# A change to a kernel

A Trainium2 kernel in raw Bass. Each change is traced through the code before it is run; then its result is given, and at the end why.

## The inputs

From the reference program:

~~~python
kernel_name = 'mk_adaln_attn_ffn_d1_seqx_r4_b85a25'
~~~

The reference program's inputs, by name, type and shape:

~~~text
x: float32 [64, 64, 512]
itok_B_1_198: int32 [64]
itok_B_0_6: int32 [64]
L0_cond_weights: float32 [200, 64, 64]
L0_attn_Wq: float32 [512, 512]
L0_attn_bq: float32 [512]
L0_attn_Wk: float32 [512, 256]
L0_attn_bk: float32 [256]
L0_attn_Wv: float32 [512, 256]
L0_attn_bv: float32 [256]
L0_attn_Wo: float32 [512, 512]
L0_attn_bo: float32 [512]
L0_attn_Wr: float32 [512, 16]
L0_attn_br: float32 [16]
L0_cond2_W: float32 [512, 512]
L0_cond2_A: float32 [8, 16, 512]
L0_cond2_Bm: float32 [8, 512, 16]
L0_cond2_scalings: float32 [8]
L0_ffn_gate_W_packed: int32 [4096, 256]
L0_ffn_gate_scales: float32 [4096, 16]
L0_ffn_up_W_packed: int32 [4096, 256]
L0_ffn_up_scales: float32 [4096, 16]
L0_ffn_down_W_packed: int32 [512, 2048]
L0_ffn_down_scales: float32 [512, 128]
~~~

## The kernel

This version passes the check below. Parts that the changes do not touch are left out, as marked.

~~~python
from contextlib import ExitStack
import numpy as np
import concourse.bass as bass
from concourse import mybir
F32 = mybir.dt.float32
F32R = mybir.dt.float32r
I32 = mybir.dt.int32
U32 = mybir.dt.uint32
BF16 = mybir.dt.bfloat16
ALU = mybir.AluOpType
ACT = mybir.ActivationFunctionType
AX_X = mybir.AxisListType.X
# ... lines 13 to 16 left out
TOK = 256
# ... lines 18 to 24 left out
HI, LO = 0, 1
THREE = [(HI, HI), (HI, LO), (LO, HI)]
def build(nc, a, out):
    B, C, D = a["x"].shape
    NCP = a["gate_packed"].shape[0]
    KC = D // P
    NB = TOK // C
    NP = NB // 2
    NT = B // NB
# ... lines 34 to 39 left out
    HALF = TILE // 2
    TOPK = C // 2
    MIXES = 4
    assert D == TILE and C == 64 and KC == 4 and NS == 4 and NQ == 4 and NF == 8 and NG == 8 and NCP == 16 and NT == 2 * NF
# ... lines 44 to 49 left out
    x_v = a["x"].rearrange("(t q b) c d -> t (b c) q d", q=NP, b=2)
    x1_v = out.rearrange("(t q b) c d -> t (b c) q d", q=NP, b=2)
    out_tiles = out.rearrange("(t e q b) c d -> t (b c) (e q) d", e=2, q=2, b=2)
    cond_rows = a["cond_weights"].rearrange("s c d -> (s c) d")
    with ExitStack() as ctx:
        def sem(name):
            return ctx.enter_context(nc.semaphore(name))
# ... lines 57 to 68 left out
        with ExitStack() as token_stage:
            sb = sb_in(token_stage)
            ps = ps_in(token_stage)
            wq = sb("wq", [P, 2, KC, 512], F32R)
            wk = sb("wk", [P, 2, KC, 256], F32R)
            wv = sb("wv", [P, 2, KC, 256], F32R)
            k_diagonal = sb("k_diagonal", [P, 2, NB, 2, 4, C], F32R)
            x_in = sb("x_in", [P, 2, NP, D], F32)
            wo = sb("wo", [P, 2, KC, 512], F32R)
            with ExitStack() as staging:
                w_stage = sb_in(staging)("w_stage", [P, 2, KC, 512], F32)
                wa_stage = sb_in(staging)("wa_stage", [P, KC, P], F32)
                wb_stage = sb_in(staging)("wb_stage", [P, D], F32)
                batch_rows_f = sb_in(staging)("batch_rows_f", [2 * NB, NB, P], F32)
            probs = sb("probs", [P, NP, KV_HEADS, 2, C], F32)
            probsT = sb("probsT", [P, KV_HEADS, P], F32)
            attnT = sb("attnT", [P, 2, KC, P], F32R)
            x1T = sb("x1T", [P, 2, KC, TOK], F32R)
            hs = sb("hs", [P, 2, KC, TOK], F32R)
            q_parts = sb("q_parts", [P, 2, 2, NB, 2, C], F32R)
            w2 = sb("w2", [P, 2, KC, 512], F32R)
            wr = sb("wr", [P, 2, KC, HEADS], F32R)
            wa = sb("wa", [P, 2, KC, P], F32R)
# ... lines 92 to 107 left out
            mix = sb("mix", [P, MIXES, NP, C], F32)
            mix_tile = sb("mix_tile", [P, 2, NP, 2, C], F32)
            x1 = sb("x1", [P, NP, D], F32)
# ... lines 111 to 115 left out
            rope_in = sb("rope_in", [P, 2, 2, TOK], F32)
            rope_sin = sb("rope_sin", [P, 2, TOK], F32)
            v_sb = sb("v_sb", [P, NP, KV_HEADS, HD], F32)
            row_max = sb("row_max", [P, NP, 2, KV_HEADS], F32)
            row_sum = sb("row_sum", [P, NP, 2, KV_HEADS], F32)
            row_inv = sb("row_inv", [P, NP, 2, KV_HEADS], F32)
            xa = sb("xa", [P, TOK], F32)
            z_sb = xa[0:HEADS, :]
            k_whole = sb("k_whole", [P, 2, TOK], F32R)
            xa_parts = sb("xa_parts", [P, 2, TOK], F32R)
            h_mats = sb("h_mats", [P, 2, NM + 1, P], F32)
            h_out = sb("h_out", [P, NM, 2, P], F32R)
            proj = [ps(f"proj{i}", [P, 512], F32) for i in range(2)]
            scores = [ps(f"scores{q}", [P, 2, KV_HEADS, C], F32) for q in range(NP)]
# ... lines 130 to 135 stand in the diff
            gu_slot = [sb(f"gu_slot{j}", [P, NM, 2, 256], F32R) for j in range(2)]
            first_tile = sb("h_in0", [P, NM, 2, 2, HALF], F32R)
            gu_slot += [sb(f"gu_slot{j}", [P, NM, 2, 256], F32R) for j in range(2, NS)]
            copy_p1 = sb("copy_p1", [P, HALF], F32)
            copy_p6 = sb("copy_p6", [P, HALF], F32)
            copy_p5 = sb("copy_p5", [P, HALF], F32)
            gate_val = sb("gate_val", [P, 2, 2, HALF], F32)
            up_val = sb("up_val", [P, 2, HALF], F32)
# ... lines 144 to 156 left out
        cond_row_ready = sem("cond_row_ready")
        mix_ld = [sem(f"mix_ld{n}") for n in range(MIXES)]
        raw_ld = [sem(f"raw_ld{n}") for n in range(4)]
        raw_hi, raw_lo = sem("raw_hi"), sem("raw_lo")
        mix_cleared, mix_ready = sem("mix_cleared"), sem("mix_ready")
        scores_full, pv_step = sem("scores_full"), sem("pv_step")
        x_ld = [sem("x_ld0"), sem("x_ld1")]
# ... lines 164 to 169 stand in the diff
        k_cleared, k_hi, k_lo, k_ready = sem("k_cleared"), sem("k_hi"), sem("k_lo"), sem("k_ready")
        q_hi, q_ready = sem("q_hi"), [sem("q_ready0"), sem("q_ready1")]
        scores_max, scores_used = sem("scores_max"), sem("scores_used")
        exp_done, sum_step, probs_ready = sem("exp_done"), sem("sum_step"), sem("probs_ready")
        pT_full, pT_used = sem("pT_full"), sem("pT_used")
        pv_full, pv_hi, pv_used = sem("pv_full"), sem("pv_hi"), sem("pv_used")
        turn_full, turn_hi, turn_used = sem("turn_full"), sem("turn_hi"), sem("turn_used")
# ... lines 177 to 191 left out
        acc_stored = [sem("acc_stored0"), sem("acc_stored1")]
        p1_full, p2_full, p6_full, p7_full = sem("p1_full"), sem("p2_full"), sem("p6_full"), sem("p7_full")
        p5_full, p3_full, p4_full = sem("p5_full"), sem("p3_full"), sem("p4_full")
        p1_copied, p6_copied, p5_copied = sem("p1_copied"), sem("p6_copied"), sem("p5_copied")
        gate_first, gate_second, up_first, up_second = sem("gate_first"), sem("gate_second"), sem("up_first"), sem("up_second")
        down_done, down_full, acc_added = sem("down_done"), sem("down_full"), sem("acc_added")
        sq_done, gin_done, tanh_done, gval_done = sem("sq_done"), sem("gin_done"), sem("tanh_done"), sem("gval_done")
# ... lines 199 to 206 stand in the diff
        PRIMED = 1
        AHEAD, BEHIND = "ahead", "behind"
        def uses_before(it, name):
            bank = BANK[name]
            def count(names):
                return sum(BANK[x] == bank for x in names)
            if isinstance(it, str) and it == AHEAD:
                return count(HEAD[:HEAD.index(name)])
            before = USES[:USES.index(name)]
            if isinstance(it, int) and it == 0:
                return count(HEAD) + count([x for x in before if x not in TAIL])
            start = count(HEAD) - count(TAIL)
            if isinstance(it, str) and it == BEHIND:
                return start + (NT - 1) * count(USES) + count(TAIL) + count(BODY) + count(TAIL[:TAIL.index(name)])
            if isinstance(it, int) and it == NT - 1:
                return start + it * count(USES) + count([x for x in before if x not in HEAD])
            return start + it * count(USES) + count(before)
        def full_wait(eng, it, name):
            eng.wait_ge(proj_full[BANK[name]], uses_before(it, name) + 1)
            return proj[BANK[name]]
        def evacuated(eng, it, name):
            eng.wait_ge(proj_free[BANK[name]], uses_before(it, name) + 1 + PRIMED)
# ... lines 229 to 235 left out
        def raw_views(j):
            _, parts, cols, n = RAW[j]
            if cols is None:
                return stages[n][:], parts[:, HI, :], parts[:, LO, :]
            return stages[n][:, :, 0:cols], parts[:, HI], parts[:, LO]
        EARLY = 3
        SLOTS = [2 if t < 2 else 1 for t in range(NT)]
        UNITS = [[divmod(u, 6) for u in range(sum(SLOTS[:t]), sum(SLOTS[:t + 1]))] for t in range(NT)]
# ... lines 244 to 248 left out
        DQ = 8
# ... lines 250 to 259 left out
        def _(sp):
            sp.sem_inc(x1_stored, PRIMED)
# ... lines 262 to 284 left out
            def route(it, t):
                evacuated(sp, it, "z")
# ... lines 287 to 302 left out
            def iteration(t):
# ... lines 304 to 315 left out
                evacuated(sp, t, "o0")
                passed()
                evacuated(sp, t, "o1")
# ... lines 319 to 334 left out
            route(AHEAD, 0)
# ... lines 336 to 340 left out
            evacuated(sp, NT - 2, "q3")
            weights_stored(1)
            load_gate_up(0, 0)
            sp.wait_ge(scores_full, NT * NP)
# ... lines 345 to 353 left out
            evacuated(sp, BEHIND, "h3")
# ... lines 355 to 360 left out
            sp.wait_ge(x1_stored, NT * 16 + PRIMED)
# ... lines 362 to 431 left out
        def _(pool):
# ... lines 433 to 448 left out
            def gather(t):
                if t >= MIXES:
                    pool.wait_ge(mix_ready, (t - MIXES + 1) * 2)
                for q in range(NP):
                    pair = t * NP + q
# ... lines 454 to 459 left out
            def split_store(c, n, step, src, parts, dst, order="p n u h -> p n u h"):
# ... lines 461 to 466 left out
                pool.tensor_copy(parts[:, :, HI, :], src).then_inc(w_step, 1)
                pool.wait_ge(w_step, step + 1)
                pool.tensor_tensor(parts[:, :, LO, :], src, parts[:, :, HI, :].bitcast(F32), ALU.subtract).then_inc(w_step, 1)
# ... lines 470 to 475 left out
            def scale_unit(c, k, last=False):
                row = ROW[k]
                s0 = c * WSTEPS + WSTEP[k]
                pool.wait_ge(dq_step, c * 6 * DQ + (k + 1) * DQ)
                pool.tensor_tensor(lut_v[:, row], lut_v[:, row], signed_scale[:].bitcast(F32), ALU.mult).then_inc(w_step, 1)
                if k < 3:
                    load_packed(c, k + 3)
                elif not last:
                    load_packed(c + 1, k - 3)
            def store_unit(c, k):
# ... lines 486 to 500 left out
                combine(s0 + 2, s2, s1, a11, ALU.subtract)
                split_store(c, n0 + 1, s0 + 3, lut_v[:, THIRD_ROW], w_parts[:, 1], w_scr[c, chunk, :, W_S1:W_S2 + 1])
                combine(s0 + 5, a21, a11, a21, ALU.subtract)
                split_store(c, n0 + 2, s0 + 6, lut_v[:, UP_ROW], w_parts[:, 0], w_scr[c, chunk, :, W_S3:W_A22 + 1])
                combine(s0 + 8, a12, a12, s2, ALU.subtract)
                split_store(c, n0 + 3, s0 + 9, lut_v[:, GATE_ROW, 1:2], w_parts[:, 1, 0:1], w_scr[c, chunk, :, W_S4:W_S4 + 1])
            def k_low(t):
                pool.wait_ge(k_hi, t + 1)
                pool.tensor_tensor(rope_in[:, 0], rope_in[:, 0], k_whole[:].bitcast(F32), ALU.subtract).then_inc(k_lo, 1)
            def q_low(t):
                pool.wait_ge(q_hi, t * 2 + 1)
                pool.tensor_tensor(q_parts[:, LO, 0].rearrange("p b r c -> p r b c"), rope_in[:, 1].rearrange("p r (b c) -> p r b c", c=C),
                                   q_parts[:, HI, 0].rearrange("p b r c -> p r b c").bitcast(F32), ALU.subtract).then_inc(q_ready[0], 1)
            def spread(it, t, c):
                s0 = (t * 2 + c) * 4
                m = h_mats[:, c]
                evacuated(pool, it, f"h{2 * c}")
                passed()
                evacuated(pool, it, f"h{2 * c + 1}")
                passed()
                pool.tensor_tensor(m[:, H_T1], m[:, H_B12], m[:, H_B11], ALU.subtract).then_inc(h_combined, 1)
                pool.tensor_tensor(m[:, H_T3], m[:, H_B22], m[:, H_B12], ALU.subtract).then_inc(h_combined, 1)
                pool.wait_ge(h_combined, s0 + 1)
                pool.tensor_tensor(m[:, H_T2], m[:, H_B22], m[:, H_T1], ALU.subtract).then_inc(h_combined, 1)
                pool.wait_ge(h_combined, s0 + 3)
                pool.tensor_tensor(m[:, H_T4], m[:, H_B21], m[:, H_T2], ALU.subtract).then_inc(h_combined, 1)
            def iteration(t):
                pool.wait_ge(x1_stored, t * 16 + PRIMED)
                passed()
                pool.wait_ge(turn_used, t * NP + PRIMED)
                passed()
                for q in range(NP):
                    ins = pool.tensor_tensor(x1[:, q, :], x_in[:, t % 2, q, :], bo[:], ALU.add)
                ins.then_inc(residual_ready, 1)
                if t > 0:
# ... lines 536 to 544 stand in the diff
                    store_unit(*UNITS[t][0])
                    scale_unit(*UNITS[t][1])
                if t > 0:
                    spread(t, t - 1, 1)
                if t < NT - 1:
                    q_low(t + 1)
            pool.wait_ge(const_ld, N_CONST * 16)
            pool.wait_ge(x_ld[0], 16)
# ... lines 553 to 555 left out
            q_low(0)
# ... lines 557 to 562 left out
            store_unit(*UNITS[NT - 1][-1])
            with pool.Fori(EARLY, NCP - 1) as c:
                for k in range(6):
                    scale_unit(c, k)
                    store_unit(c, k)
            for k in range(6):
                scale_unit(NCP - 1, k, last=True)
# ... lines 570 to 573 left out
        def _(pe):
            def passed():
                pe.sem_inc(pe_passed, 1)
            def ready(it, name):
                pe.wait_ge(proj_free[BANK[name]], uses_before(it, name) + PRIMED)
                return proj[BANK[name]], proj_full[BANK[name]]
            def products(out_ap, pairs, start=True, stop=True):
                for n, (lhsT, rhs) in enumerate(pairs):
                    ins = pe.matmul(out_ap, lhsT, rhs, start=(start and n == 0), stop=(stop and n == len(pairs) - 1))
                return ins
            def mixing(it, t, tt, par, chunks):
# ... lines 585 to 599 stand in the diff
                n = int(name[1])
                products(bank[:, 0:TOK], [(w[:, i, c, n * P:(n + 1) * P], hs[:, j, c, :]) for c in range(KC) for i, j in THREE]).then_inc(done, 1)
            def value(it, q):
                bank, done = ready(it, f"v{q}")
                products(bank[:, 0:256], [(hs[:, i, c, q * P:(q + 1) * P], wv[:, j, c, :]) for c in range(KC) for i, j in THREE]).then_inc(done, 1)
            def score(t, q):
                if not (isinstance(t, int) and t == 0):
                    pe.wait_ge(pT_used, (t - 1) * NP + q + 1)
# ... lines 608 to 610 left out
                for b in range(2):
                    for gc in range(2):
                        for i, j in THREE:
                            ins = pe.matmul(scores[q][:, b, 4 * gc:4 * gc + 4, :].rearrange("p g c -> p (g c)"),
# ... lines 615 to 617 left out
                ins.then_inc(scores_full, 1)
            def turn_probs(t, q):
                pe.wait_ge(probs_ready, t * NP + q + 1)
                for g in range(KV_HEADS):
                    ins = pe.transpose(pT[q][:, g, :], probs[:, q, g].rearrange("p b c -> p (b c)"), identity[:])
                ins.then_inc(pT_full, 1)
            def attend(it, t, q):
                pe.wait_ge(pT_used, t * NP + q + 1)
                pe.wait_ge(pv_used, t * NP + q + PRIMED)
                evacuated(pe, it, f"v{q}")
                passed()
                for b in range(2):
                    if b == 1:
                        pe.wait_ge(pv_step, t * NP + q + 1)
                        passed()
                    rows = slice(b * C, (b + 1) * C)
                    for g in range(KV_HEADS):
                        gc, i = g // 4, g % 4
                        ins = pe.matmul(pv[32 * i:32 * i + 32, gc, :, b, :], v_sb[rows, q, g, :], probsT[rows, g, :],
                                        start=True, stop=True, tile_position=(b * C, 32 * i))
                    ins.then_inc(pv_step if b == 0 else pv_full, 1)
            def turn_rows(it, t, q):
                evacuated(pe, it, f"o{q}")
                pe.wait_ge(turn_used, t * NP + q + PRIMED)
                for c in range(KC):
                    ins = pe.transpose(turn[:, c, :], x1[:, q, c * P:(c + 1) * P], identity[:])
                ins.then_inc(turn_full, 1)
            def out_proj(it, t, q):
                bank, done = ready(it, f"o{q}")
                pe.wait_ge(pv_used, t * NP + q + 1 + PRIMED)
                products(bank[:], [(attnT[:, i, c, :], wo[:, j, c, :]) for c in range(KC) for i, j in THREE]).then_inc(done, 1)
            def adapter_ranks(it, t):
                bank, done = ready(it, "xa")
                pe.wait_ge(turn_used, (t + 1) * NP + PRIMED)
                products(bank[:, 0:TOK], [(wa[:, i, c, :], x1T[:, j, c, :]) for c in range(KC) for i, j in THREE]).then_inc(done, 1)
            def hidden_main(it, n):
                bank, done = ready(it, f"h{n}")
                products(bank[:, 0:TOK], [(w2[:, i, c, n * P:(n + 1) * P], x1T[:, j, c, :]) for c in range(KC) for i, j in THREE], stop=False)
            def hidden_adapter(n):
                products(proj[BANK[f"h{n}"]][:, 0:TOK], [(wb[:, i, n * P:(n + 1) * P], xa_parts[:, j, :]) for i, j in THREE],
                         start=False).then_inc(proj_full[BANK[f"h{n}"]], 1)
# ... lines 659 to 661 left out
                pe.wait_ge(xa_lo, t + 1)
                hidden_adapter(0)
                hidden_adapter(1)
            def hidden_rest(it):
                for n in (2, 3):
                    hidden_main(it, n)
                    hidden_adapter(n)
            def iteration(t, par, tt_next, do_tail=True, do_head=True):
# ... lines 670 to 677 stand in the diff
                    pe.wait_ge(half, t + 1)
                score(t, 0)
                if do_tail:
                    adapter_ranks(it, t - 1)
                score(t, 1)
                if do_tail:
# ... lines 684 to 694 stand in the diff
                if do_tail:
                    hidden_rest(it)
                if not do_tail:
                    pe.wait_ge(raw_lo, SPLIT["wo"])
                out_proj(it, t, 0)
                attend(it, t, 1)
                if do_head:
                    for n in range(4):
# ... lines 703 to 713 stand in the diff
            pe.wait_ge(raw_lo, SPLIT["wq"])
            for name in ("q0", "q1", "q2", "q3"):
                project(AHEAD, name, wq)
            iteration(0, 0, 0, do_tail=False)
            pe.wait_ge(raw_lo, len(RAW))
            for t in range(1, NT - 1):
                iteration(t, t % 2, (t + 1) // 2)
            iteration(NT - 1, 1, 0, do_head=False)
# ... lines 722 to 724 left out
            def product(bank, j, par, w, h, start=True):
                pairs = [(gu_slot[j][:, w, u, c * P:(c + 1) * P], h_in[par][:, h, c, v, :]) for c in range(2) for u, v in THREE]
                for n, (lhsT, rhs) in enumerate(pairs):
                    ins = pe.matmul(bank[:, 0:HALF], lhsT, rhs, start=(start and n == 0), stop=(n == len(pairs) - 1), skip_group_check=True)
                return ins
            def down_piece(i, j, tc, first=False):
                if j == 0 and not first:
                    pe.wait_ge(acc_added, (i - 1) * NQ + tc + 1)
                for m, (u, v) in enumerate(THREE):
                    ins = pe.matmul(down[tc][:].rearrange("p (k h) -> p k h", k=2), inter_parts[:, j % 2, u, tc * P:(tc + 1) * P], d_slot[j][:, :, v, :],
                                    start=(j == 0 and m == 0), stop=(j == NS - 1 and m == 2))
                if j == NS - 1:
                    ins.then_inc(down_full, 1)
                elif tc == NQ - 1:
                    ins.then_inc(down_done, 1)
            def ffn_step(g, pair, par, j, first=False):
# ... lines 741 to 743 left out
                do_down = j >= 2 or not first
                first_down = first and j >= 2
# ... lines 746 to 748 left out
                if j >= 2 or not first:
                    pe.wait_ge(gate_second, n - 1)
                product(bank_a[j % 2], j, par, W_A11, H_B11).then_inc(p1_full, 1)
                if j >= 1 or not first:
# ... lines 753 to 761 left out
                if j >= 1 or not first:
# ... lines 763 to 779 left out
            for j in range(NS):
                if j == 2:
                    for name in ("h2", "h3"):
                        evacuated(pe, BEHIND, name)
                ffn_step(0, 0, 0, j, first=True)
# ... lines 785 to 798 left out
        def _(act):
            def split(j):
                stage, hi, lo = raw_views(j)
                act.wait_ge(raw_ld[RAW[j][3]], (len(stage_uses(j)) + 1) * 16)
                act.activation(hi, stage, ACT.Copy).then_inc(raw_hi, 1)
            def mix_diagonal(t, par):
                act.wait_ge(mix_ld[t % MIXES], (t // MIXES + 1) * NP * 16)
# ... lines 806 to 814 stand in the diff
                act.activation(z_sb, bank[0:HEADS, 0:TOK], ACT.Identity, bias=br[:, 0:1]).then_inc(proj_free[BANK["z"]], 1)
            def rope_bias(it, t, c):
                name = ROPE[c]
                bank = full_wait(act, it, name)
                bias = bk[:, c:c + 1] if c < 2 else bq[:, c - 2:c - 1]
                if c >= 4:
                    act.wait_ge(k_ready, t + 1)
                act.activation(rope_in[:, c // 2 % 2, c % 2, :], bank[:, 0:TOK], ACT.Identity, bias=bias).then_inc(proj_free[BANK[name]], 1)
            def k_high(t):
                act.wait_ge(rope_done, t * 3 + 1)
                act.activation(k_whole[:], rope_in[:, 0], ACT.Copy).then_inc(k_hi, 1)
            def k_place(t):
                act.wait_ge(k_hi, t + 1)
                for part, src in ((HI, k_whole), (LO, rope_in[:, 0])):
                    if part == LO:
                        act.wait_ge(k_lo, t + 1)
                    for i in range(4):
                        rows = slice(32 * i, 32 * i + 32)
                        ins = act.activation(k_diagonal[rows, part, :, :, i, :], src[rows].rearrange("p k (b c) -> p b k c", c=C), ACT.Copy)
                ins.then_inc(k_ready, 1)
            def q_high(t, gc):
                act.wait_ge(rope_done, t * 3 + gc + 2)
                act.activation(q_parts[:, HI, gc].rearrange("p b r c -> p r b c"), rope_in[:, 1 - gc].rearrange("p r (b c) -> p r b c", c=C),
                               ACT.Copy).then_inc(q_hi, 1)
            def exp(t, q):
                act.wait_ge(scores_used, t * NP + q + 1)
                act.activation(probs[:, q], probs[:, q], ACT.Exp, scale=ATT_SCALE).then_inc(exp_done, 1)
            def probs_turned(t, q):
                act.wait_ge(pT_full, t * NP + q + 1)
                act.activation(probsT[:], pT[q], ACT.Copy).then_inc(pT_used, 1)
            def heads_high(t, q):
                act.wait_ge(pv_full, t * NP + q + 1)
                act.activation(attnT[:, HI].rearrange("p k n -> p (k n)"), pv[:].rearrange("p g r b c -> p (g r b c)"), ACT.Copy).then_inc(pv_hi, 1)
            def rows_high(t, q):
                act.wait_ge(turn_full, t * NP + q + 1)
                act.activation(x1T[:, HI, :, q * P:(q + 1) * P], turn[:], ACT.Copy).then_inc(turn_hi, 1)
            def ranks(it):
                evacuated(act, it, "xa")
                act.activation(xa_parts[:, HI, :], xa[:], ACT.Copy).then_inc(xa_hi, 1)
            def hidden(it, t, n):
                bank = full_wait(act, it, f"h{n}")
# ... lines 856 to 859 left out
                act.activation(dst, bank[:, 0:TOK].rearrange("p (q c) -> p q c", q=NP), ACT.Copy).then_inc(proj_free[BANK[f"h{n}"]], 1)
            def hidden_high(t, c):
# ... lines 862 to 866 left out
                act.activation(h_out[:, :, HI, :], h_mats[:, c, 0:NM, :], ACT.Copy).then_inc(h_hi, 1)
            def iteration(t, par, do_tail=True, do_head=True):
                it = t
                if do_head:
                    mix_diagonal(t + 1, 1 - par)
                exp(t, 0)
                if do_tail:
                    ranks(it)
                    hidden(it, t - 1, 0)
# ... lines 876 to 885 stand in the diff
                    rope_bias(it, t + 1, 0)
                    rope_bias(it, t + 1, 1)
                probs_turned(t, 1)
                if do_tail:
                    hidden_high(t - 1, 0)
                    hidden(it, t - 1, 2)
                if do_head:
                    k_high(t + 1)
                if do_tail:
                    hidden(it, t - 1, 3)
                if do_head:
                    k_place(t + 1)
                heads_high(t, 1)
# ... lines 899 to 909 stand in the diff
            split(1)
            act.wait_ge(mix_cleared, 1)
# ... lines 912 to 918 stand in the diff
            rope_bias(AHEAD, 0, 0)
            rope_bias(AHEAD, 0, 1)
            split(5)
            act.wait_ge(k_cleared, 1)
            k_high(0)
            rope_bias(AHEAD, 0, 2)
            rope_bias(AHEAD, 0, 3)
            k_place(0)
            q_high(0, 0)
            rope_bias(AHEAD, 0, 4)
            rope_bias(AHEAD, 0, 5)
            split(6)
            q_high(0, 1)
# ... lines 932 to 935 left out
            iteration(NT - 1, 1, do_head=False)
            ranks(BEHIND)
            for n in range(KC):
# ... lines 939 to 946 left out
            def inter_high(n, b):
                act.wait_ge(inter_done, n + 1)
                act.activation(inter_parts[:, b, HI, :], inter[:].rearrange("p q c -> p (q c)"), ACT.Copy).then_inc(inter_hi, 1)
# ... lines 950 to 954 left out
            def ffn_tile(i, first=False):
                for j in range(NS):
                    b, n = j % 2, i * NS + j
                    started = j > 0 or not first
# ... lines 959 to 961 left out
                    act.activation(copy_p1[:], bank_a[b][:, 0:HALF], ACT.Copy).then_inc(p1_copied, 1)
# ... lines 963 to 967 left out
                    act.activation(copy_p6[:], bank_a[b][:, 0:HALF], ACT.Copy).then_inc(p6_copied, 1)
                    if started:
                        if j == 3 or not first:
                            parts_free(i, j)
                        inter_high(n - 1, 1 - b)
                    if first and j < 2:
# ... lines 974 to 977 left out
                    act.activation(copy_p5[:], bank_a[b][:, 0:HALF], ACT.Copy).then_inc(p5_copied, 1)
                    act.wait_ge(p3_full, n + 1)
                    act.activation(gate_val[:, b, 1, :], bank_a[b][:, 0:HALF], ACT.Copy).then_inc(gate_second, 1)
            ffn_tile(0, first=True)
# ... lines 982 to 989 left out
        def _(dve):
            for q in (*proj_free, pv_used, turn_used):
                dve.sem_inc(q, PRIMED)
# ... lines 993 to 997 left out
            def dequantise(c, k, first, last):
                b = k % 3
                base = (c * 6 + k) * DQ
                start = isinstance(c, int) and c == 0
                for o in range(first, last):
                    if o == 0:
                        dve.wait_ge(packed_ld[b], packed_count(c, k))
                        if k > 0 or not start:
                            dve.wait_ge(dq_step, base)
                        dve.tensor_scalar(magnitude[:, 0], packed[:, b, :], 0, 7, ALU.logical_shift_right, ALU.bitwise_and).then_inc(dq_step, 1)
                    elif o == 1:
                        dve.tensor_scalar(magnitude[:, 1], packed[:, b, :], 4, 7, ALU.logical_shift_right, ALU.bitwise_and).then_inc(dq_step, 1)
                    elif o == 2:
                        if k > 0:
                            dve.wait_ge(w_step, c * WSTEPS + WSTEP[k - 1] + 1)
                        elif not start:
                            dve.wait_ge(w_step, c * WSTEPS - WSTEPS + WSTEP[5] + 1)
                        dve.tensor_scalar(signed_scale[:, 0], packed[:, b, :], 28, -2 ** 31, ALU.logical_shift_left, ALU.bitwise_and).then_inc(dq_step, 1)
                    elif o == 3:
                        dve.tensor_scalar(signed_scale[:, 1], packed[:, b, :], 24, -2 ** 31, ALU.logical_shift_left, ALU.bitwise_and).then_inc(dq_step, 1)
                    elif o == 4:
                        dve.wait_ge(dq_step, base + 2)
                        dve.tensor_scalar(lut_line[:], magnitude[:], 2.0, -8.0, ALU.mult, ALU.add).then_inc(dq_step, 1)
                    elif o == 5:
                        dve.wait_ge(dq_step, base + 4)
                        dve.tensor_tensor(signed_scale[:], signed_scale[:], scales[:, b, :].bitcast(I32).unsqueeze(1).to_broadcast([P, 2, 256]),
                                          ALU.bitwise_xor).then_inc(dq_step, 1)
                    elif o == 6:
                        dve.wait_ge(dq_step, base + 5)
                        dve.scalar_tensor_tensor(lut_line[:], magnitude[:], -2.0, lut_line[:], ALU.add, ALU.max).then_inc(dq_step, 1)
                    else:
                        dve.wait_ge(dq_step, base + 7)
                        if k == 0 and not start:
                            dve.wait_ge(w_step, c * WSTEPS)
                        elif k == 1:
                            dve.wait_ge(w_step, c * WSTEPS + WSTEP[1])
                        elif k >= 4:
                            dve.wait_ge(w_step, c * WSTEPS + WSTEP[4])
                        dve.scalar_tensor_tensor(lut_v[:, ROW[k]], magnitude[:], 0.5, lut_line[:], ALU.mult, ALU.max).then_inc(dq_step, 1)
            def split(j):
                stage, hi, lo = raw_views(j)
                dve.wait_ge(raw_hi, j + 1)
# ... lines 1040 to 1049 stand in the diff
                    return buf.rearrange("p k (b c) -> p (k b) c", c=C)
                s0 = (t * 3 + n) * 3
                if not (isinstance(t, int) and t == 0 and n == 0):
                    dve.wait_ge(rope_done, t * 3 + n)
                    passed()
                for c in (2 * n, 2 * n + 1):
                    evacuated(dve, it, ROPE[c])
                    passed()
                dve.stream_shuffle(rope_sin[:], values, [(i + HD // 2) % HD for i in range(HD)]).then_inc(rope_step, 1)
                dve.wait_ge(rope_step, s0 + 1)
                dve.tensor_tensor(by_position(values), by_position(values), cos[:].unsqueeze(1).to_broadcast([P, 2 * NB, C]), ALU.mult).then_inc(rope_step, 1)
                dve.tensor_tensor(by_position(rope_sin[:]), by_position(rope_sin[:]), sin[:].unsqueeze(1).to_broadcast([P, 2 * NB, C]), ALU.mult).then_inc(rope_step, 1)
                dve.wait_ge(rope_step, s0 + 3)
                dve.tensor_tensor(values, values, rope_sin[:], ALU.add).then_inc(rope_done, 1)
            def q_low(t):
                dve.wait_ge(q_hi, t * 2 + 2)
                dve.tensor_tensor(q_parts[:, LO, 1].rearrange("p b r c -> p r b c"), rope_in[:, 0].rearrange("p r (b c) -> p r b c", c=C),
                                  q_parts[:, HI, 1].rearrange("p b r c -> p r b c").bitcast(F32), ALU.subtract).then_inc(q_ready[1], 1)
# ... lines 1068 to 1081 left out
            def value(it, q):
                bank = full_wait(dve, it, f"v{q}")
                dve.tensor_tensor(v_sb[:, q].rearrange("p g d -> p (g d)"), bank[:, 0:256], bv[:], ALU.add).then_inc(proj_free[BANK[f"v{q}"]], 1)
            def softmax_shift(t, q):
                dve.wait_ge(scores_full, t * NP + q + 1)
                dve.tensor_reduce(row_max[:, q], scores[q][:], AX_X, ALU.max).then_inc(scores_max, 1)
                dve.wait_ge(scores_max, t * NP + q + 1)
                dve.tensor_tensor(probs[:, q].rearrange("p g b c -> p b g c"), scores[q][:],
                                  row_max[:, q].unsqueeze(3).to_broadcast([P, 2, KV_HEADS, C]), ALU.subtract).then_inc(scores_used, 1)
            def softmax_sum(t, q):
                dve.wait_ge(exp_done, t * NP + q + 1)
                dve.tensor_reduce(row_sum[:, q], probs[:, q].rearrange("p g b c -> p b g c"), AX_X, ALU.add).then_inc(sum_step, 1)
                dve.wait_ge(sum_step, (t * NP + q) * 2 + 1)
                dve.reciprocal(row_inv[:, q], row_sum[:, q]).then_inc(sum_step, 1)
            def normalise(t, q):
                dve.wait_ge(sum_step, (t * NP + q) * 2 + 2)
                pr = probs[:, q].rearrange("p g b c -> p b g c")
                dve.tensor_tensor(pr, pr, row_inv[:, q].unsqueeze(3).to_broadcast([P, 2, KV_HEADS, C]), ALU.mult).then_inc(probs_ready, 1)
            def heads_low(t, q):
                dve.wait_ge(pv_hi, t * NP + q + 1)
                dve.tensor_tensor(attnT[:, LO].rearrange("p k n -> p (k n)"), pv[:].rearrange("p g r b c -> p (g r b c)"),
                                  attnT[:, HI].rearrange("p k n -> p (k n)").bitcast(F32), ALU.subtract).then_inc(pv_used, 1)
            def rows_low(t, q):
                dve.wait_ge(turn_hi, t * NP + q + 1)
                hi, lo = (x1T[:, u, :, q * P:(q + 1) * P] for u in (HI, LO))
                dve.tensor_tensor(lo, turn[:], hi.bitcast(F32), ALU.subtract).then_inc(turn_used, 1)
            def add_residual(it, t, q):
                bank = full_wait(dve, it, f"o{q}")
                if q == 0:
                    dve.wait_ge(residual_ready, t + 1)
                dve.tensor_tensor(x1[:, q, :], bank[:], x1[:, q, :], ALU.add).then_inc(proj_free[BANK[f"o{q}"]], 1)
            def mask_ranks(it, t):
                bank = full_wait(dve, it, "xa")
                dve.tensor_tensor(xa[:].rearrange("p (b c) -> p b c", c=C), bank[:, 0:TOK].rearrange("p (b c) -> p b c", c=C),
                                  adapter_mask[:, bass.ds(t * NB, NB)].unsqueeze(2).to_broadcast([P, NB, C]), ALU.mult).then_inc(proj_free[BANK["xa"]], 1)
            def ranks_low(t):
                dve.wait_ge(xa_hi, t + 1)
                dve.tensor_tensor(xa_parts[:, LO, :], xa[:], xa_parts[:, HI, :].bitcast(F32), ALU.subtract).then_inc(xa_lo, 1)
            def hidden_low(t, c):
                dve.wait_ge(h_hi, t * 2 + c + 1)
                dve.tensor_tensor(h_out[:, :, LO, :], h_mats[:, c, 0:NM, :], h_out[:, :, HI, :].bitcast(F32), ALU.subtract).then_inc(h_lo, 1)
            def iteration(t, do_tail=True, do_head=True):
                it = t
                first, second = UNITS[t][0], (UNITS[t] + [None])[1]
                value(it, 0)
                value(it, 1)
                softmax_shift(t, 0)
                dequantise(*first, 0, 4)
                if do_tail:
                    mask_ranks(it, t - 1)
                softmax_sum(t, 0)
                if do_tail:
                    ranks_low(t - 1)
# ... lines 1135 to 1147 stand in the diff
                    rope(it, t + 1, 0)
                if do_tail:
                    hidden_low(t - 1, 0)
                if second is not None:
                    dequantise(*second, 4, DQ)
                add_residual(it, t, 0)
                if do_head:
                    top_keys(t + 1)
# ... lines 1156 to 1168 stand in the diff
            dve.wait_ge(const_ld, N_CONST * 16)
            dve.tensor_copy(batch_rows[:], batch_rows_f[:])
            dve.tensor_scalar(adapter_mask[:], adapter_of[:], columns[:, 1:2], adapter_scale[:, 0:1],
                              ALU.is_equal, ALU.mult).then_inc(const_made, 1)
            mixed(0, range(KC))
            split(4)
            rope(AHEAD, 0, 0)
            split(5)
            rope(AHEAD, 0, 1)
            top_keys(0)
            rope(AHEAD, 0, 2)
            split(6)
            q_low(0)
            split(7)
            iteration(0, do_tail=False)
            for t in range(1, NT - 1):
                iteration(t)
            iteration(NT - 1, do_head=False)
# ... lines 1187 to 1205 left out
            def inter_low(n, b):
                dve.wait_ge(inter_hi, n + 1)
                dve.tensor_tensor(inter_parts[:, b, LO, :], inter[:].rearrange("p q c -> p (q c)"), inter_parts[:, b, HI, :].bitcast(F32), ALU.subtract) \
# ... lines 1209 to 1220 left out
            def ffn_tile(pair, par, first=False, block_c=None, turn=0):
                i = pair * 2 + par
                o = turn * PER_TILE
                def dequantised(o, count):
                    if block_c is not None:
                        dequantise(block_c, o // DQ, o % DQ, o % DQ + count)
                    return o + count
                for j in range(NS):
                    b, n = j % 2, i * NS + j
                    started = j > 0 or not first
# ... lines 1231 to 1236 left out
                    if j == 2 and not first:
# ... lines 1238 to 1241 left out
                    if first and j < 2:
                        hidden_low(NT - 1, j)
                    up_from_s3(n)
                    if j == 1 and not first:
                        add_down(i - 1, 1 - par, pair + par, (0, 1))
                    o = dequantised(o, OPS[j][1])
            def four_tiles(quarter, block_c=None, first=False):
                for r in range(4):
                    ffn_tile(quarter * 2 + r // 2, r % 2, first=(first and r == 0), block_c=block_c, turn=r)
            assert 4 * PER_TILE == 6 * DQ
            four_tiles(0, block_c=EARLY, first=True)
# ... lines 1253 to 1270 left out
def kernel(**inputs):
# ... lines 1272 to 1278 left out
    B, C, D = x.shape
    MLP = get("L0_ffn_gate_W_packed").shape[0]
    NCP = MLP // 256
    NB = TOK // C
# ... lines 1283 to 1343 left out
~~~

## The check

Each version is built for the chip and then run in the instruction-level simulator with its race detector on. The run must end, and the outputs must be finite and agree with the reference within bounds. A version can fail by a data race, a semaphore race, a deadlock, NaN or inf, wrong values, a read of memory that it has not written, or a refusal by the build. The simulator fills memory that was never written with NaN and refuses most reads of bytes that still belong to an earlier tile. The race detector takes semaphore waits and drains, with what follows from them, as order. Queue order serves between TensorE's matmuls and transposes, except in the row-tile case below; on another engine it does not order a compute instruction's write after an earlier compute instruction's read, whatever the distance. It also counts as data races, when nothing orders them, two engines on one PSUM bank and 32-partition quadrant, reads included; two matmuls from different row tiles of one tiling mode into one bank and quadrant; and two Pool instructions in which different Q7 cores both read or both write the same 16 partitions, the cores being counted from each operand's start partition. A wait on an engine's compute instruction covers its earlier compute instructions. Most reads of SBUF or PSUM bytes last written under another tensor's name are refused, padding included.

## Change 1, to the kernel above

~~~diff
--- before.py
+++ after.py
@@ -130,6 +130,7 @@
             pT = [bank[:].rearrange("p b (h e) c -> p (b h) (e c)", e=2) for bank in scores]
             pv = ps("pv", [P, 2, 2, 2, C], F32)
             turn = ps("turn", [P, KC, P], F32)
+            hs_bank = turn[:].rearrange("p k n -> p (k n)")
         with ExitStack() as ffn_stage:
             sb = sb_in(ffn_stage)
             ps = ps_in(ffn_stage)
@@ -164,6 +165,7 @@
         proj_full = [sem("proj_full0"), sem("proj_full1")]
         proj_free = [sem("proj_free0"), sem("proj_free1")]
         hs_hi = sem("hs_hi")
+        mix_full, mix_used = sem("mix_full"), sem("mix_used")
         z_stored, z_ld = sem("z_stored"), sem("z_ld")
         topk_step, bias_ready, bias_stored, bias_ld = sem("topk_step"), sem("bias_ready"), sem("bias_stored"), sem("bias_ld")
         rope_step, rope_done = sem("rope_step"), sem("rope_done")
@@ -199,8 +201,8 @@
         inter_done, inter_hi, inter_ready = sem("inter_done"), sem("inter_hi"), sem("inter_ready")
         TAIL = ["xa", "h0", "h1", "h2", "h3"]
         BODY = ["v0", "v1", "o0", "o1"]
-        HEAD = ["hs0", "hs1", "hs2", "hs3", "z", "k0", "k1", "q0", "q1", "q2", "q3"]
-        USES = ["v0", "v1", "xa", "h0", "h1", "hs0", "hs1", "hs2", "hs3", "z", "k0", "k1", "h2", "h3", "o0",
+        HEAD = ["hs0", "hs1", "z", "k0", "k1", "q0", "q1", "q2", "q3"]
+        USES = ["v0", "v1", "xa", "h0", "h1", "hs0", "hs1", "z", "k0", "k1", "h2", "h3", "o0",
                 "q0", "q1", "q2", "q3", "o1"]
         BANK = {name: n % 2 for n, name in enumerate(USES)}
         ROPE = ("k0", "k1", "q0", "q1", "q2", "q3")
@@ -536,9 +538,9 @@
                     store_unit(*UNITS[t - 1][-1])
                 if t + MIXES < NT:
                     gather(t + MIXES)
-                scale_unit(*UNITS[t][0])
                 if t > 0:
                     spread(t, t - 1, 0)
+                scale_unit(*UNITS[t][0])
                 if t < NT - 1:
                     k_low(t + 1)
                 if len(UNITS[t]) > 1:
@@ -585,15 +587,18 @@
                 pe.wait_ge(x_ld[par], (tt + 1) * 16)
                 pe.wait_ge(mix_ready, t * 2 + 2)
                 for c in chunks:
-                    bank, done = ready(it, f"hs{c}")
+                    if c < 2:
+                        bank, done = ready(it, f"hs{c}")
+                    else:
+                        pe.wait_ge(turn_used, max(t - 1, 0) * NP + PRIMED)
+                        bank, done = hs_bank[:, (c - 2) * TOK:(c - 1) * TOK], mix_full
                     for q in range(NP):
                         ins = pe.matmul(bank[:, q * P:(q + 1) * P], x_in[:, par, q, c * P:(c + 1) * P],
                                         mix_tile[:, par, q].rearrange("p b c -> p (b c)"), start=True, stop=True)
                     ins.then_inc(done, 1)
-            def routing(it):
+            def routing(it, t):
                 bank, done = ready(it, "z")
-                evacuated(pe, it, "hs2")
-                evacuated(pe, it, "hs3")
+                pe.wait_ge(mix_used, t * 2 + 2)
                 products(bank[0:HEADS, 0:TOK], [(wr[:, i, c, :], hs[:, j, c, :]) for c in range(KC) for i, j in THREE]).then_inc(done, 1)
             def project(it, name, w):
                 bank, done = ready(it, name)
@@ -670,8 +675,8 @@
                 it = t
                 if not do_tail:
                     pe.wait_ge(raw_lo, SPLIT["wv"])
-                value(it, 0)
-                value(it, 1)
+                    value(it, 0)
+                    value(it, 1)
                 pe.wait_ge(bias_ld, (t + 1) * 16)
                 pe.wait_ge(k_ready, t + 1)
                 for half in q_ready:
@@ -684,11 +689,10 @@
                     hidden_first(it, t - 1)
                 turn_probs(t, 0)
                 if do_head:
-                    mixing(it, t + 1, tt_next, 1 - par, (0, 1))
+                    mixing(it, t + 1, tt_next, 1 - par, range(KC))
                 attend(it, t, 0)
                 if do_head:
-                    mixing(it, t + 1, tt_next, 1 - par, (2, 3))
-                    routing(it)
+                    routing(it, t + 1)
                     project(it, "k0", wk)
                     project(it, "k1", wk)
                 turn_probs(t, 1)
@@ -703,11 +707,15 @@
                         project(it, f"q{n}", wq)
                 turn_rows(it, t, 0)
                 out_proj(it, t, 1)
+                if do_head:
+                    value(it + 1, 0)
                 turn_rows(it, t, 1)
+                if do_head:
+                    value(it + 1, 1)
             mixing(AHEAD, 0, 0, 0, range(KC))
             pe.wait_ge(const_made, 1)
             pe.wait_ge(raw_lo, SPLIT["wr"])
-            routing(AHEAD)
+            routing(AHEAD, 0)
             pe.wait_ge(raw_lo, SPLIT["wk"])
             for name in ("k0", "k1"):
                 project(AHEAD, name, wk)
@@ -806,9 +814,13 @@
                 for b in range(2):
                     rows = slice(b * C, (b + 1) * C)
                     act.activation(mix_tile[rows, par, :, b, :], mix[rows, t % MIXES, :, :], ACT.Copy).then_inc(mix_ready, 1)
-            def mixed(it, chunks):
+            def mixed(it, t, chunks):
                 for c in chunks:
-                    bank = full_wait(act, it, f"hs{c}")
+                    if c < 2:
+                        bank = full_wait(act, it, f"hs{c}")
+                    else:
+                        act.wait_ge(mix_full, t * 2 + c - 1)
+                        bank = hs_bank[:, (c - 2) * TOK:(c - 1) * TOK]
                     act.activation(hs[:, HI, c, :], bank[:, 0:TOK], ACT.Copy).then_inc(hs_hi, 1)
             def logits(it):
                 bank = full_wait(act, it, "z")
@@ -876,10 +888,8 @@
                     hidden(it, t - 1, 1)
                 probs_turned(t, 0)
                 if do_head:
-                    mixed(it, (0, 1))
+                    mixed(it, t + 1, range(KC))
                 exp(t, 1)
-                if do_head:
-                    mixed(it, (2, 3))
                 heads_high(t, 0)
                 if do_head:
                     logits(it)
@@ -899,11 +909,12 @@
                 if do_head:
                     for n in (2, 3, 4, 5):
                         rope_bias(it, t + 1, n)
+                rows_high(t, 0)
+                if do_head:
+                    q_high(t + 1, 0)
                 if do_tail:
                     hidden_high(t - 1, 1)
-                rows_high(t, 0)
-                if do_head:
-                    q_high(t + 1, 0)
+                if do_head:
                     q_high(t + 1, 1)
                 rows_high(t, 1)
             split(0)
@@ -912,7 +923,7 @@
             mix_diagonal(0, 0)
             split(2)
             split(3)
-            mixed(AHEAD, range(KC))
+            mixed(AHEAD, 0, range(KC))
             act.wait_ge(const_ld, N_CONST * 16)
             logits(AHEAD)
             split(4)
@@ -1040,10 +1051,10 @@
                 dve.tensor_tensor(lo, stage, hi.bitcast(F32), ALU.subtract).then_inc(raw_lo, 1)
             def mixed(t, chunks):
                 for c in chunks:
-                    name = f"hs{c}"
+                    bank, used = (proj[BANK[f"hs{c}"]][:, 0:TOK], proj_free[BANK[f"hs{c}"]]) if c < 2 else \
+                                 (hs_bank[:, (c - 2) * TOK:(c - 1) * TOK], mix_used)
                     dve.wait_ge(hs_hi, t * KC + c + 1)
-                    dve.tensor_tensor(hs[:, LO, c, :], proj[BANK[name]][:, 0:TOK], hs[:, HI, c, :].bitcast(F32), ALU.subtract) \
-                       .then_inc(proj_free[BANK[name]], 1)
+                    dve.tensor_tensor(hs[:, LO, c, :], bank, hs[:, HI, c, :].bitcast(F32), ALU.subtract).then_inc(used, 1)
             def rope(it, t, n):
                 values = rope_in[:, n % 2]
                 def by_position(buf):
@@ -1135,13 +1146,12 @@
                 normalise(t, 0)
                 softmax_shift(t, 1)
                 if do_head:
-                    mixed(t + 1, (0, 1))
-                dequantise(*first, 4, DQ)
-                if do_head:
-                    mixed(t + 1, (2, 3))
+                    mixed(t + 1, range(KC))
+                dequantise(*first, 4, DQ - 2)
                 softmax_sum(t, 1)
                 normalise(t, 1)
                 heads_low(t, 0)
+                dequantise(*first, DQ - 2, DQ)
                 if second is not None:
                     dequantise(*second, 0, 4)
                 if do_head:
@@ -1156,13 +1166,13 @@
                 heads_low(t, 1)
                 if do_head:
                     rope(it, t + 1, 1)
+                    rope(it, t + 1, 2)
+                add_residual(it, t, 1)
+                rows_low(t, 0)
+                if do_head:
+                    q_low(t + 1)
                 if do_tail:
                     hidden_low(t - 1, 1)
-                rows_low(t, 0)
-                add_residual(it, t, 1)
-                if do_head:
-                    rope(it, t + 1, 2)
-                    q_low(t + 1)
                 rows_low(t, 1)
             for j in range(4):
                 split(j)
~~~

### Trace

1. Hunks in order.
 - `hs_bank`: a flat view of `turn`, [P, 512] F32.
 - New semaphores `mix_full` and `mix_used`.
 - `HEAD` and `USES` lose hs2 and hs3.
 - Pool: `spread(t, t - 1, 0)` moves before `scale_unit`.
 - PE `mixing`: chunks 2 and 3 go to `hs_bank`. `routing` waits on `mix_used`.
 - PE iteration: `value` for t>0 moves to the end of the previous iteration; all four mix chunks come before `attend(t, 0)`.
 - ACT `mixed` takes t and reads `hs_bank` for c≥2; the two calls merge; `rows_high(t, 0)` and `q_high(t+1, 0)` move before `hidden_high(t-1, 1)`.
 - DVE `mixed` reads `hs_bank` and increments `mix_used`; `dequantise` is split at 6; the end-of-iteration calls are reordered.

2. Bank parity. New `USES` has 18 names: v0=0, v1=1, xa=0, h0=1, h1=0, hs0=1, hs1=0, z=1, k0=0, k1=1, h2=0, h3=1, o0=0, q0=1, q1=0, q2=1, q3=0, o1=1. PE order in iteration t is xa, h0, h1, hs0, hs1, z, k0, k1, h2, h3, o0, q0..q3, o1, then v0 and v1 of t+1. That is the `USES` order with the next v pair at the front. Counts agree.

3. Do the edge counts hold for the moved `value`? `value(it + 1, 0)` at t=0 uses it=1: start + count(USES), where start = HEAD − TAIL. Before it stand HEAD, then iteration 0 without TAIL, which is the same number. At t=NT-2, it=NT-1 gives start + (NT-1)·count(USES) with an empty `before`. Nothing is off; DVE reads with the same formula.

4. `v_sb` and `hs` lifetimes. DVE `value(t+1, q)` overwrites `v_sb[:, q]` after `proj_full` of a matmul issued behind `attend(t, q)`. The Trainium skill's TensorE page says matmuls complete in program order, so that wait covers attend's reads. `hs` for t+1 is read by `value(t+1)` before PE issues the next mixing, whose completions gate ACT's overwrite. Both close.

5. Is `turn` free when the mix lands there? Mixing for tile t+1 in iteration t waits `turn_used >= max(t, 0) * 2 + 1`. With PRIMED=1 and two `rows_low` per iteration, that is 1 at t=0, 3 at t=1, 2t+1 in general, so every earlier turn has been consumed. The prologue waits for 1, the primed value. Going the other way, `turn_rows(t, 0)` comes after `routing(it, t + 1)`, which waits `mix_used >= (t+1)*2 + 2`, both chunks of t+1 read by DVE. Each DVE read follows `hs_hi`, hence ACT's read. Between mix and turn the handover is sound.

6. What lies inside the mix phase itself? `turn` is [P, 4, 128] F32: 4·128·4 = 2048 bytes per partition, exactly one PSUM bank. Chunk 2 has columns 0:256 and chunk 3 has columns 256:512, both in that bank and on all four quadrants. The columns are disjoint, but the check counts bank × quadrant. The PSUM page of the Trainium skill likewise reports that disjoint columns of one bank still collide, a read against a read included.

7. PE against ACT, prologue t=0. For c=2, PE waits `turn_used >= 1`, runs two matmuls, and the last increments `mix_full` to 1. For c=3, PE waits `turn_used >= 1` again, already met, and writes columns 256:512 at once; `mix_full` becomes 2. ACT for c=2 executes `act.wait_ge(mix_full, t * 2 + c - 1)`, which is 1, then reads columns 0:256. Could anything hold PE's c=3 matmuls until that read ends? The only wait between them is `turn_used`, which DVE's `rows_low` increments, not ACT. Could anything hold ACT until c=3 is done? Its threshold is 1, met by c=2 alone. So a TensorE write and a ScalarE read of one bank and quadrant stand unordered.

8. A middle trip, t+1=5: mixing waits `turn_used >= 9` for both chunks, c=2 brings `mix_full` to 11 and c=3 to 12. ACT's c=2 wait is 5·2+1 = 11. The same gap. The last mixing, tile NT-1, has the same thresholds relative to its counts.

9. ACT against DVE. DVE for c=2 waits `hs_hi >= t*4 + 3`, incremented by ACT's c=2 copy, then reads `hs_bank` columns 0:256. ACT goes straight on to c=3 after `mix_full >= t*2 + 2` and reads columns 256:512. ACT has no wait on `mix_used`. Two engines read one bank unordered, a second instance. DVE's c=2 read is likewise unordered with PE's c=3 write. Chunks 0 and 1 avoid this through separate banks `proj[1]` and `proj[0]`, gated by `proj_free`.

10. Can a deadlock come first? DVE reaches `mixed(t + 1, ...)` after `softmax_shift(t, 1)`, and ACT's `exp(t, 1)` needs only that shift. `heads_low(t, 0)` needs `heads_high(t, 0)`, which needs `attend(t, 0)`, whose `probsT` comes from ACT before its mix. The later half of `dequantise` feeds Pool's `scale_unit`, then `k_low`; DVE reaches it without waiting on `k_lo`. `spread` 0 needs only h0 and h1 evacuated. ACT's `q_high(t+1, 1)` now follows `hidden_high(t-1, 1)`, and DVE's `q_low` waits for it; Pool's `spread` 1 needs dequantised units that DVE has already issued. The printed lines show no cycle.

11. Other operands: `hs_bank` is an F32 PSUM write from TensorE and one PSUM input for ACT and for DVE, all legal. No space is added. `mix_full` is incremented by PE alone and `mix_used` by DVE alone, so no mixed increments meet a wait.

12. Weighing. Counts, lifetimes and the handover between mix and turn hold. Chunks 2 and 3 share one bank with no order between PE's second chunk and ACT's read of the first, nor between ACT's second read and DVE's first. This appears in the prologue already, before any other suspected place, and the waits leave it open on every schedule. The forecast is a PSUM bank conflict reported as a data race.

Verdict before the run: it fails with a data race (chance of passing: 4 in 100).

### Result

The version failed with a data race.

~~~text
PsumBankConflict: PSUM bank conflict (core 0): Activation READ(turn) and the earlier PE WRITE(turn) both use PSUM bank 7, partitions 0-31, and nothing orders them: the earlier instruction is PE instruction #8 and engine Activation is only synchronized with PE instructions through #6.
Prior Instruction I-2428 :  PE Matmult out=[dt.float32@turn_set+384:[[512, 128], [1, 128]]] in=[dt.float32@mix_tile_set+128:[[512, 128], [1, 128]], dt.float32@x_in_set+896:[[2048, 128], [1, 128]]] start_tensor_calc=True stop_tensor_calc=True tile_size=(128, 128) tile_position=(0, 0)  update:S[mix_full]++1
Current Instruction I-9662 : ACT Activation wait:S[mix_full]>=1 out=[dt.float32r@hs_set+512:[[2048, 128], [1, 256]]] in=[dt.float32@turn_set:[[512, 128], [1, 256]], 0, 1, 0] func=ActivationFunctionType.Copy  update:S[hs_hi]++1
~~~

## Trying a fix

Step 7 found this fault. PE instruction #8 is chunk 3's last matmul, at turn+384, which raises mix_full to 2. ACT, reading chunk 2 after mix_full>=1, is synchronized only through #6. Step 9's ACT/DVE overlap in bank 7 needs the same cure.

~~~diff
--- before.py
+++ after.py
@@ -820,5 +820,5 @@
                         bank = full_wait(act, it, f"hs{c}")
                     else:
-                        act.wait_ge(mix_full, t * 2 + c - 1)
+                        act.wait_ge(mix_full, t * 2 + 2)
                         bank = hs_bank[:, (c - 2) * TOK:(c - 1) * TOK]
                     act.activation(hs[:, HI, c, :], bank[:, 0:TOK], ACT.Copy).then_inc(hs_hi, 1)
@@ -1054,5 +1054,5 @@
                     bank, used = (proj[BANK[f"hs{c}"]][:, 0:TOK], proj_free[BANK[f"hs{c}"]]) if c < 2 else \
                                  (hs_bank[:, (c - 2) * TOK:(c - 1) * TOK], mix_used)
-                    dve.wait_ge(hs_hi, t * KC + c + 1)
+                    dve.wait_ge(hs_hi, t * KC + (c + 1 if c < 2 else KC))
                     dve.tensor_tensor(hs[:, LO, c, :], bank, hs[:, HI, c, :].bitcast(F32), ALU.subtract).then_inc(used, 1)
             def rope(it, t, n):
~~~

ACT now reads hs_bank only after both PE chunks, and DVE only after both ACT copies; mix_used already holds the next turn write back. No cycle arises, since PE's chunk 3 needs no ACT read of chunk 2 and ACT's chunk 3 copy needs no DVE read. The counts 2t+2 and 4t+4 are reached exactly. The remaining risk is a second fault in the reordered tail or in left-out lines, which seems small. Chance of passing: 87 in 100.

The patched version passed the check.

The run confirms that both waits together clear the bank conflict and that no second fault stops the patched version in the simulator; it was not run on a chip. The DVE hunk was not tested alone, though step 9's overlap calls for it. The patch cures the fault. It gives up only the overlaps inside the shared bank, which were the conflict, and keeps the move to `hs_bank` and the reordered queues. The printed lines show no other place to mend.

## Why change 1 failed

The deciding rule is in the stated check and the Trainium skill's PSUM page: two engines in one bank and quadrant conflict even at disjoint columns, reads included. Before the change, chunks 2 and 3 had a `proj` bank each, and `proj_full`, `hs_hi` and `proj_free` ordered PE, ACT and DVE on it.

A chip is exposed too: the PSUM page measured `PSUM_COLLISION`, with wrong data mostly reaching the colliding readers, when such accesses overlap. This kernel on a chip: not run.

The trace in hindsight. Step 7 decided it, and its account holds. The counts in steps 5 and 8 recompute: `turn_used` 9, `mix_full` 11 and 12, ACT's threshold 11. Step 9's second fault, ACT's chunk 3 read beside DVE's chunk 2 read, follows from the code but is not in the message; the patched version does not have it, since DVE waits for both of ACT's copies. Step 10 leans partly on left-out lines, such as the waits in `hidden` and `hidden_high`. The patched version keeps the reordered queues and ran to the end, which settles that deadlock doubt in the simulator.

To carry over. When separately signalled results are moved from two PSUM banks into one, check that each read by one engine is ordered, before or after, with each write there by another, and that reads on different engines are ordered among themselves, wherever they share a quadrant of that bank, disjoint columns or not.
